# A change to a kernel

A Trainium2 kernel in raw Bass. Each change is traced through the code before it is run; then its result is given, and at the end why.

## The inputs

From the reference program:

~~~python
kernel_name = 'mk_dlrm_tower_d1_rec_r8_ae8f63'
~~~

The reference program's inputs, by name, type and shape:

~~~text
dense_ctx: float32 [512, 16]
ids: int32 [512, 27]
tbl_0: float32 [1000, 128]
tbl_1: float32 [125000, 128]
tbl_2: float32 [12500, 128]
tbl_3: float32 [1000, 128]
tbl_4: float32 [12500, 128]
tbl_5: float32 [1250, 128]
tbl_6: float32 [1000, 128]
tbl_7: float32 [12500, 128]
tbl_8: float32 [1250, 128]
tbl_9: float32 [1000, 128]
tbl_10: float32 [1250, 128]
tbl_11: float32 [1250, 128]
tbl_12: float32 [12500, 128]
tbl_13: float32 [12500, 128]
tbl_14: float32 [1000, 128]
tbl_15: float32 [12500, 128]
tbl_16: float32 [1250, 128]
tbl_17: float32 [1000, 128]
tbl_18: float32 [1250, 128]
tbl_19: float32 [12500, 128]
tbl_20: float32 [1000, 128]
tbl_21: float32 [1000, 128]
tbl_22: float32 [12500, 128]
tbl_23: float32 [1000, 128]
tbl_24: float32 [1000, 128]
tbl_25: float32 [1000, 128]
tbl_26: float32 [1000, 128]
W_top1: float32 [367, 512]
b_top1: float32 [512]
W_top2: float32 [512, 256]
b_top2: float32 [256]
W_top3: float32 [256, 1]
~~~

## The kernel

This version passes the check below.

~~~python
from contextlib import ExitStack
import concourse.bass as bass
from concourse import mybir
F32 = mybir.dt.float32
F32R = mybir.dt.float32r
F16 = mybir.dt.float16
I32 = mybir.dt.int32
U32 = mybir.dt.uint32
ALU = mybir.AluOpType
ACT = mybir.ActivationFunctionType
P = 128
DMA = 16
FEATURES = 27
D = 128
LOOKED = [0, 3, 6, 9, 14, 17, 20, 21, 23, 24, 25]
GATHERED = [[1, 2, 4, 5], [7, 8, 10, 11], [12, 13, 15, 16], [18, 19, 22, 26]]
FEATURE_AT = [*LOOKED, *(f for group in GATHERED for f in group)]
CHUNKS = 8
VOCAB = P * CHUNKS
N_LOOK = len(LOOKED)
N_GATHER = FEATURES - N_LOOK
GROUPS = len(GATHERED)
TILES = 4
TURNS = TILES * GROUPS
RING = 2
HIGHS = 3
FIRST_ONEHOTS = 3
ONEHOTS = 12
SIDE = FEATURES - 1
SLOTS = 32
WEIGHTS = SLOTS + SIDE
QUARTERS = 4
STEPS = 8
G_RING = 3
PARTS = [(0, 2), (2, 3), (3, 4)]
WIDEST = 2 * P
def pair_of(i):
    return i * (i - 1) // 2
def turned_by_dve(n):
    return n >= 3 * GROUPS and n % 2 == 0
def turned_before(n, dve):
    return sum(turned_by_dve(x) == dve for x in range(n))
def build(nc, dense_ctx, ids_rows, ids_look, tbl_look, tables, W_top1, b_top1, W_top2, b_top2, W_top3, y):
    batch, n_dense = dense_ctx.shape
    n_in, n_h1 = W_top1.shape
    n_h2 = W_top2.shape[1]
    pairs = pair_of(FEATURES)
    k1 = [(k, min(P, n_in - k)) for k in range(0, n_in, P)]
    m1, m2 = n_h1 // P, n_h2 // P
    half1 = m1 // 2
    parts = [(a * P, b * P) for a, b in PARTS]
    assert n_in == pairs + n_dense and m2 == 2 and m1 == 4 and batch == TILES * P
    with ExitStack() as ctx:
        def sb(name, shape, dt=F32):
            return ctx.enter_context(nc.sbuf_tensor(name, shape, dt))
        def ps(name, shape):
            return ctx.enter_context(nc.psum_tensor(name, shape, F32))
        def sem(name):
            return ctx.enter_context(nc.semaphore(name))
        ident = sb("ident", [P, P])
        ident16 = sb("ident16", [P, P], F16)
        vocab_col = sb("vocab_col", [P, CHUNKS], I32)
        vocab = sb("vocab", [P, CHUNKS])
        ids_all = sb("ids_all", [P, TILES, FEATURES], I32)
        ids_l = sb("ids_l", [N_LOOK, batch], I32)
        ids16 = sb("ids16", [N_LOOK, batch], F16)
        early = sb("early", [P, N_LOOK * CHUNKS * D])
        ids_row = sb("ids_row", [P, RING, batch], F16)
        high = sb("high", [P, HIGHS, CHUNKS, D], F32R)
        low = sb("low", [P, RING, CHUNKS, D], F32R)
        onehot = sb("onehot", [P, ONEHOTS, batch], F32R)
        X = sb("X", [P, 2, N_GATHER, D])
        ET = sb("ET", [P, batch, SLOTS])
        Z = sb("Z", [P, TILES, len(k1) * P])
        ZT = sb("ZT", [P, len(k1), batch])
        h1T = sb("h1T", [P, m1, WIDEST])
        h2T = sb("h2T", [P, m2, WIDEST])
        w1 = sb("w1", [P, len(k1), n_h1])
        w2 = sb("w2", [P, m1, n_h2])
        w3 = sb("w3", [P, m2])
        b1 = sb("b1", [P, m1])
        b2 = sb("b2", [P, m2])
        y_sb = sb("y_sb", [1, batch])
        ps_l = [ps(f"ps_l{i}", [P, 512]) for i in range(2)]
        ps_i = [ps(f"ps_i{i}", [P, 512]) for i in range(2)]
        ps_x = [ps(f"ps_x{i}", [P, 4, P]) for i in range(2)]
        ps_g = [ps(f"ps_g{i}", [P, 512]) for i in range(2)]
        tbl = early[:, 0:N_LOOK * CHUNKS * D].rearrange("v (f c d) -> v f c d", f=N_LOOK, c=CHUNKS)
        G = early[0:SIDE, 0:G_RING * SIDE * P].rearrange("j (t i p) -> j t i p", t=G_RING, i=SIDE)
        ident_zero, ident_ready, ident16_ready = sem("ident_zero"), sem("ident_ready"), sem("ident16_ready")
        numbered, vocab_ready = sem("numbered"), sem("vocab_ready")
        ids_in, look_in, ids16_ready = sem("ids_in"), sem("look_in"), sem("ids16_ready")
        ids_spread, row_ready = sem("ids_spread"), sem("row_ready")
        high_ready, low_ready = sem("high_ready"), sem("low_ready")
        tbl_in = [sem(f"tbl_in{f}") for f in range(N_LOOK)]
        onehot_ready = sem("onehot_ready")
        chunk_done, et_l = sem("chunk_done"), sem("et_l")
        edge_ready = sem("edge_ready")
        x_in = [[sem(f"x_in{b}{g}") for g in range(GROUPS)] for b in range(2)]
        turned = sem("turned")
        et_x_dve, et_x_act = sem("et_x_dve"), sem("et_x_act")
        dense_in, w1_in, w2_in, small_in = sem("dense_in"), sem("w1_in"), sem("w2_in"), sem("small_in")
        dots, g_dve, g_act = sem("dots"), sem("g_dve"), sem("g_act")
        z_laid, z_kept, z_turned, zt_kept = sem("z_laid"), sem("z_kept"), sem("z_turned"), sem("zt_kept")
        h1_done, h1_dve, h1_act = sem("h1_done"), sem("h1_dve"), sem("h1_act")
        h2_done, h2_dve, h2_act = sem("h2_done"), sem("h2_dve"), sem("h2_act")
        y_done, y_kept, y_out = sem("y_done"), sem("y_kept"), sem("y_out")
        block = ctx.enter_context(nc.Block())
        @block.sync
        def _(sp):
            sp.dma_start(ids_l[:, :], ids_look).then_inc(look_in, DMA)
            sp.dma_start(ids_all[:, :, :], ids_rows.rearrange("(t p) f -> p t f", t=TILES)).then_inc(ids_in, DMA)
            for f in range(1, N_LOOK):
                sp.dma_start(tbl[:, f, :, :].rearrange("v c d -> v (c d)"), tbl_look[f, :, :]).then_inc(tbl_in[f], DMA)
            sp.dma_start(Z[:, :, pairs:n_in], dense_ctx.rearrange("(t p) c -> p t c", t=TILES)).then_inc(dense_in, DMA)
            for c, (k, kn) in enumerate(k1):
                sp.dma_start(w1[0:kn, c, :], W_top1[k:k + kn, :]).then_inc(w1_in, DMA)
            sp.dma_start(w2[:, :, :], W_top2.rearrange("(c p) n -> p c n", p=P)).then_inc(w2_in, DMA)
            sp.wait_ge(y_kept, len(PARTS))
            sp.dma_start(y.rearrange("b o -> o b"), y_sb[:, :]).then_inc(y_out, DMA)
            sp.wait_ge(y_out, DMA)
        @block.gpsimd
        def _(pool):
            pool.memset(ident[:, :], 0.0).then_inc(ident_zero, 1)
            pool.iota(vocab_col[:, :], pattern=[[1, CHUNKS]], base=0, channel_multiplier=CHUNKS).then_inc(numbered, 1)
            pool.wait_ge(ident_zero, 1)
            pool.affine_select(out=ident[:, :], in_=ident[:, :], compare_op=ALU.not_equal, fill=1.0,
                               base=0, pattern=[[-1, P]], channel_multiplier=1).then_inc(ident_ready, 1)
            pool.wait_ge(ids_in, DMA)
            for t in range(TILES):
                at = 0
                for g, group in enumerate(GATHERED):
                    if t >= 2:
                        pool.wait_ge(turned, (t - 2) * GROUPS + g + 1)
                    for f in group:
                        pool.indirect_dma_start(
                            out=X[:, t % 2, at, :], out_offset=None, in_=tables[f][:, :],
                            in_offset=bass.IndirectOffsetOnAxis(ap=ids_all[:, t, f:f + 1].bitcast(U32), axis=0),
                        ).then_inc(x_in[t % 2][g], DMA)
                        at += 1
        @block.tensor
        def _(pe):
            def spread_ids(f):
                if f >= 2:
                    pe.wait_ge(row_ready, f - 1)
                pe.matmul(ps_i[f % 2][:, 0:batch], ident16[0:N_LOOK, f:f + 1].to_broadcast([N_LOOK, P]),
                          ids16[:, :], start=True, stop=True).then_inc(ids_spread, 1)
            def look_up(f):
                pe.wait_ge(high_ready, f + 1)
                pe.wait_ge(low_ready, f + 1)
                if f >= 2:
                    pe.wait_ge(et_l, f - 1)
                for c in range(CHUNKS):
                    at = f * CHUNKS + c
                    pe.wait_ge(onehot_ready, at + 1)
                    pe.matmul(ps_l[f % 2][:, 0:batch], high[:, f % HIGHS, c, :], onehot[:, at % ONEHOTS, :],
                              start=(c == 0), stop=False)
                    pe.matmul(ps_l[f % 2][:, 0:batch], low[:, f % RING, c, :], onehot[:, at % ONEHOTS, :],
                              start=False, stop=(c == CHUNKS - 1)).then_inc(chunk_done, 1)
            def turn(n):
                t, g = divmod(n, GROUPS)
                size = len(GATHERED[g])
                at = sum(len(x) for x in GATHERED[:g])
                pe.wait_ge(x_in[t % 2][g], (t // 2 + 1) * DMA * size)
                if n >= 2:
                    if turned_by_dve(n - 2):
                        pe.wait_ge(et_x_dve, turned_before(n - 1, True))
                    else:
                        pe.wait_ge(et_x_act, turned_before(n - 1, False))
                for x in range(size):
                    last = pe.transpose(ps_x[n % 2][:, x, :], X[:, t % 2, at + x, :], ident[:, :])
                last.then_inc(turned, 1)
            def products(t, r):
                e = t * QUARTERS + r
                if r == 0:
                    if t == 0:
                        pe.wait_ge(et_l, N_LOOK)
                        pe.wait_ge(edge_ready, 2)
                    if turned_before((t + 1) * GROUPS, True):
                        pe.wait_ge(et_x_dve, turned_before((t + 1) * GROUPS, True))
                    pe.wait_ge(et_x_act, turned_before((t + 1) * GROUPS, False))
                if e >= 2:
                    pe.wait_ge(g_dve, 2 * (e - 1))
                    pe.wait_ge(g_act, 2 * (e - 1))
                for n in range(STEPS):
                    for h in range(2):
                        first = t * P + 64 * h + 2 * (r * STEPS + n)
                        two = ET[:, first:first + 2, :]
                        last = pe.matmul(ps_g[e % 2][64 * h:64 * h + WEIGHTS, n * 2 * SIDE:(n + 1) * 2 * SIDE],
                                         two.rearrange("d s f -> d (s f)")[:, 0:WEIGHTS], two[:, :, 1:FEATURES],
                                         start=True, stop=True)
                last.then_inc(dots, 1)
            def lay(t):
                pe.wait_ge(g_dve, 2 * QUARTERS * (t + 1))
                pe.wait_ge(g_act, 2 * QUARTERS * (t + 1))
                if t:
                    pe.wait_ge(z_kept, t)
                for i in range(1, FEATURES):
                    last = pe.transpose(ps_i[0][:, pair_of(i):pair_of(i + 1)], G[0:i, t % G_RING, i - 1, :],
                                        ident[0:i, 0:i])
                last.then_inc(z_laid, 1)
            def turn_z(t):
                pe.wait_ge(z_kept, t + 1)
                if t == 0:
                    pe.wait_ge(dense_in, DMA)
                else:
                    pe.wait_ge(zt_kept, t)
                for c, (k, kn) in enumerate(k1):
                    last = pe.transpose(ps_i[1][:, c * P:(c + 1) * P], Z[:, t, k:k + P], ident[:, :])
                last.then_inc(z_turned, 1)
            def first_layer(n):
                start, end = parts[n]
                w = end - start
                pe.wait_ge(zt_kept, end // P)
                if n == 0:
                    pe.wait_ge(w1_in, len(k1) * DMA)
                else:
                    pe.wait_ge(h2_act, n)
                for m in range(m1):
                    if n and m == half1:
                        pe.wait_ge(y_kept, n)
                    for c, (k, kn) in enumerate(k1):
                        last = pe.matmul(ps_l[m // half1][:, (m % half1) * w:(m % half1 + 1) * w],
                                         w1[0:kn, c, m * P:(m + 1) * P], ZT[0:kn, c, start:end],
                                         start=(c == 0), stop=(c == len(k1) - 1))
                    if m % half1 == half1 - 1:
                        last.then_inc(h1_done, 1)
            def second_layer(n):
                start, end = parts[n]
                w = end - start
                if n == 0:
                    pe.wait_ge(w2_in, DMA)
                pe.wait_ge(h1_act, (n + 1) * half1)
                for m in range(m2):
                    for c in range(m1):
                        if m == 0 and c == half1:
                            pe.wait_ge(h1_dve, (n + 1) * half1)
                        last = pe.matmul(ps_l[m][:, 0:w], w2[:, c, m * P:(m + 1) * P], h1T[:, c, 0:w],
                                         start=(c == 0), stop=(c == m1 - 1))
                    last.then_inc(h2_done, 1)
            def third_layer(n):
                start, end = parts[n]
                w = end - start
                if n == 0:
                    pe.wait_ge(small_in, 3 * DMA)
                pe.wait_ge(h2_act, n + 1)
                pe.wait_ge(h2_dve, n + 1)
                for c in range(m2):
                    last = pe.matmul(ps_l[1][0:1, WIDEST:WIDEST + w], w3[:, c:c + 1], h2T[:, c, 0:w],
                                     start=(c == 0), stop=(c == m2 - 1))
                last.then_inc(y_done, 1)
            pe.wait_ge(ident16_ready, 1)
            pe.wait_ge(ids16_ready, 1)
            spread_ids(0)
            spread_ids(1)
            pe.wait_ge(ident_ready, 1)
            look_up(0)
            spread_ids(2)
            turn(0)
            look_up(1)
            spread_ids(3)
            look_up(2)
            spread_ids(4)
            turn(1)
            look_up(3)
            spread_ids(5)
            turn(2)
            look_up(4)
            spread_ids(6)
            turn(3)
            look_up(5)
            spread_ids(7)
            look_up(6)
            spread_ids(8)
            turn(4)
            look_up(7)
            spread_ids(9)
            turn(5)
            look_up(8)
            spread_ids(10)
            turn(6)
            look_up(9)
            look_up(10)
            turn(7)
            products(0, 0)
            products(0, 1)
            products(0, 2)
            products(0, 3)
            turn(8)
            products(1, 0)
            lay(0)
            products(1, 1)
            turn_z(0)
            products(1, 2)
            turn(9)
            products(1, 3)
            turn(10)
            lay(1)
            turn_z(1)
            first_layer(0)
            turn(11)
            second_layer(0)
            turn(12)
            products(2, 0)
            products(2, 1)
            third_layer(0)
            products(2, 2)
            turn(13)
            products(2, 3)
            lay(2)
            turn(14)
            turn_z(2)
            first_layer(1)
            turn(15)
            products(3, 0)
            products(3, 1)
            second_layer(1)
            products(3, 2)
            products(3, 3)
            third_layer(1)
            lay(3)
            turn_z(3)
            first_layer(2)
            second_layer(2)
            third_layer(2)
        def et_part(n):
            t, g = divmod(n, GROUPS)
            size = len(GATHERED[g])
            at = N_LOOK + sum(len(x) for x in GATHERED[:g])
            return ET[:, t * P:(t + 1) * P, at:at + size], ps_x[n % 2][:, 0:size, :].rearrange("d f p -> d p f")
        def g_part(t, r, q):
            first = 32 * q + r * STEPS
            bank = ps_g[(t * QUARTERS + r) % 2][32 * q:32 * q + SIDE, 0:STEPS * 2 * SIDE]
            bank = bank.rearrange("j (p s i) -> j s i p", s=2, i=SIDE)
            return G[:, t % G_RING, :, first:first + STEPS], bank[:, q % 2, :, :]
        @block.vector
        def _(dve):
            def subtract(f):
                dve.wait_ge(high_ready, f + 1)
                if f >= RING:
                    dve.wait_ge(chunk_done, (f - RING + 1) * CHUNKS)
                dve.tensor_tensor(low[:, f % RING, :, :].rearrange("v c d -> v (c d)"),
                                  tbl[:, f, :, :].rearrange("v c d -> v (c d)"),
                                  high[:, f % HIGHS, :, :].rearrange("v c d -> v (c d)").bitcast(F32),
                                  ALU.subtract).then_inc(low_ready, 1)
            def make_onehot(f, first, end):
                dve.wait_ge(row_ready, f + 1)
                for c in range(first, end):
                    at = f * CHUNKS + c
                    if at >= ONEHOTS:
                        dve.wait_ge(chunk_done, at - ONEHOTS + 1)
                    dve.tensor_scalar(onehot[:, at % ONEHOTS, :], ids_row[:, f % RING, :], vocab[:, c:c + 1], None,
                                      ALU.is_equal).then_inc(onehot_ready, 1)
            def keep_turned(n):
                dve.wait_ge(turned, n + 1)
                dve.tensor_copy(*et_part(n)).then_inc(et_x_dve, 1)
            def keep_products(t, r):
                dve.wait_ge(dots, t * QUARTERS + r + 1)
                if r == 0 and t >= G_RING:
                    dve.wait_ge(z_laid, t - G_RING + 1)
                for q in range(2):
                    dve.tensor_copy(*g_part(t, r, q)).then_inc(g_dve, 1)
            def keep_z(t):
                dve.wait_ge(z_laid, t + 1)
                dve.tensor_copy(Z[:, t, 0:pairs], ps_i[0][:, 0:pairs]).then_inc(z_kept, 1)
            def keep_h1(n):
                w = parts[n][1] - parts[n][0]
                dve.wait_ge(h1_done, n * 2 + 2)
                if n:
                    dve.wait_ge(h2_done, m2 * n)
                for m in range(half1, m1):
                    dve.tensor_scalar(h1T[:, m, 0:w], ps_l[1][:, (m - half1) * w:(m - half1 + 1) * w],
                                      b1[:, m:m + 1], 0.0, ALU.add, ALU.max).then_inc(h1_dve, 1)
            def keep_h2(n):
                w = parts[n][1] - parts[n][0]
                dve.wait_ge(h2_done, n * m2 + 2)
                if n:
                    dve.wait_ge(y_done, n)
                dve.tensor_scalar(h2T[:, 1, 0:w], ps_l[1][:, 0:w], b2[:, 1:2], 0.0, ALU.add, ALU.max).then_inc(h2_dve, 1)
            def keep_y(n):
                start, end = parts[n]
                dve.wait_ge(y_done, n + 1)
                dve.tensor_copy(y_sb[:, start:end], ps_l[1][0:1, WIDEST:WIDEST + end - start]).then_inc(y_kept, 1)
            dve.memset(Z[:, :, n_in:len(k1) * P], 0.0).then_inc(edge_ready, 1)
            dve.memset(ET[:, 0:batch:2, FEATURES:SLOTS], 0.0).then_inc(edge_ready, 1)
            dve.wait_ge(ident_ready, 1)
            dve.tensor_copy(ident16[:, :], ident[:, :]).then_inc(ident16_ready, 1)
            dve.wait_ge(look_in, DMA)
            dve.tensor_copy(ids16[:, :], ids_l[:, :]).then_inc(ids16_ready, 1)
            dve.wait_ge(vocab_ready, 1)
            make_onehot(0, 0, FIRST_ONEHOTS)
            subtract(0)
            make_onehot(0, FIRST_ONEHOTS, CHUNKS)
            for f in range(1, N_LOOK):
                subtract(f)
                make_onehot(f, 0, CHUNKS)
            dve.wait_ge(small_in, 3 * DMA)
            keep_products(0, 0)
            keep_products(0, 1)
            keep_products(0, 2)
            keep_products(0, 3)
            keep_products(1, 0)
            keep_z(0)
            keep_products(1, 1)
            keep_products(1, 2)
            keep_products(1, 3)
            keep_z(1)
            keep_h1(0)
            keep_h2(0)
            keep_turned(12)
            keep_products(2, 0)
            keep_products(2, 1)
            keep_y(0)
            keep_products(2, 2)
            keep_products(2, 3)
            keep_z(2)
            keep_turned(14)
            keep_h1(1)
            keep_products(3, 0)
            keep_products(3, 1)
            keep_h2(1)
            keep_products(3, 2)
            keep_products(3, 3)
            keep_y(1)
            keep_z(3)
            keep_h1(2)
            keep_h2(2)
            keep_y(2)
        @block.scalar
        def _(act):
            def keep_row(f):
                act.wait_ge(ids_spread, f + 1)
                if f >= RING:
                    act.wait_ge(onehot_ready, (f - RING + 1) * CHUNKS)
                act.copy(ids_row[:, f % RING, :], ps_i[f % 2][:, 0:batch]).then_inc(row_ready, 1)
            def keep_high(f):
                act.wait_ge(tbl_in[f], DMA)
                if f >= HIGHS:
                    act.wait_ge(chunk_done, (f - HIGHS + 1) * CHUNKS)
                act.copy(high[:, f % HIGHS, :, :].rearrange("v c d -> v (c d)"),
                         tbl[:, f, :, :].rearrange("v c d -> v (c d)")).then_inc(high_ready, 1)
            def keep_looked_up(f):
                act.wait_ge(chunk_done, (f + 1) * CHUNKS)
                act.copy(ET[:, :, f], ps_l[f % 2][:, 0:batch]).then_inc(et_l, 1)
            def keep_turned(n):
                act.wait_ge(turned, n + 1)
                act.copy(*et_part(n)).then_inc(et_x_act, 1)
            def keep_products(t, r):
                act.wait_ge(dots, t * QUARTERS + r + 1)
                if r == 0 and t >= G_RING:
                    act.wait_ge(z_laid, t - G_RING + 1)
                for q in range(2, 4):
                    act.copy(*g_part(t, r, q)).then_inc(g_act, 1)
            def keep_zt(t):
                act.wait_ge(z_turned, t + 1)
                act.copy(ZT[:, :, t * P:(t + 1) * P],
                         ps_i[1][:, 0:len(k1) * P].rearrange("z (c p) -> z c p", c=len(k1))).then_inc(zt_kept, 1)
            def keep_h1(n):
                w = parts[n][1] - parts[n][0]
                act.wait_ge(h1_done, n * 2 + 1)
                if n:
                    act.wait_ge(h2_done, m2 * n)
                for m in range(half1):
                    act.activation(h1T[:, m, 0:w], ps_l[0][:, m * w:(m + 1) * w], ACT.Relu, bias=b1[:, m:m + 1]) \
                       .then_inc(h1_act, 1)
            def keep_h2(n):
                w = parts[n][1] - parts[n][0]
                act.wait_ge(h2_done, n * m2 + 1)
                if n:
                    act.wait_ge(y_done, n)
                act.activation(h2T[:, 0, 0:w], ps_l[0][:, 0:w], ACT.Relu, bias=b2[:, 0:1]).then_inc(h2_act, 1)
            act.dma_start(tbl[:, 0, :, :].rearrange("v c d -> v (c d)"), tbl_look[0, :, :]).then_inc(tbl_in[0], DMA)
            act.wait_ge(numbered, 1)
            act.copy(vocab[:, :], vocab_col[:, :]).then_inc(vocab_ready, 1)
            with nc.allow_non_contiguous_dma(reason="biases and W_top3, one value per partition"):
                act.dma_start(b1[:, :], b_top1.rearrange("(m p) -> p m", p=P)).then_inc(small_in, DMA)
                act.dma_start(b2[:, :], b_top2.rearrange("(m p) -> p m", p=P)).then_inc(small_in, DMA)
                act.dma_start(w3[:, :], W_top3.rearrange("(m p) o -> p (m o)", p=P)).then_inc(small_in, DMA)
            keep_row(0)
            keep_high(0)
            keep_row(1)
            keep_high(1)
            keep_high(2)
            keep_row(2)
            keep_looked_up(0)
            keep_turned(0)
            keep_high(3)
            keep_row(3)
            keep_looked_up(1)
            keep_high(4)
            keep_row(4)
            keep_looked_up(2)
            keep_turned(1)
            keep_high(5)
            keep_row(5)
            keep_looked_up(3)
            keep_turned(2)
            keep_high(6)
            keep_row(6)
            keep_looked_up(4)
            keep_turned(3)
            keep_high(7)
            keep_row(7)
            keep_looked_up(5)
            keep_high(8)
            keep_row(8)
            keep_looked_up(6)
            keep_turned(4)
            keep_high(9)
            keep_row(9)
            keep_looked_up(7)
            keep_turned(5)
            keep_high(10)
            keep_row(10)
            keep_looked_up(8)
            keep_turned(6)
            keep_looked_up(9)
            keep_looked_up(10)
            keep_turned(7)
            act.wait_ge(small_in, 3 * DMA)
            keep_products(0, 0)
            keep_products(0, 1)
            keep_products(0, 2)
            keep_products(0, 3)
            keep_turned(8)
            keep_products(1, 0)
            keep_products(1, 1)
            keep_zt(0)
            keep_products(1, 2)
            keep_turned(9)
            keep_products(1, 3)
            keep_turned(10)
            keep_zt(1)
            keep_h1(0)
            keep_turned(11)
            keep_h2(0)
            keep_products(2, 0)
            keep_products(2, 1)
            keep_products(2, 2)
            keep_turned(13)
            keep_products(2, 3)
            keep_zt(2)
            keep_h1(1)
            keep_turned(15)
            keep_products(3, 0)
            keep_products(3, 1)
            keep_h2(1)
            keep_products(3, 2)
            keep_products(3, 3)
            keep_zt(3)
            keep_h1(2)
            keep_h2(2)
def kernel(**inputs):
    import numpy as np
    import concourse.bacc as bacc
    from concourse import mybir
    from concourse.bass_utils import run_bass_kernel_spmd
    nc = bacc.Bacc("TRN2", target_bir_lowering=False, num_devices=1)
    arrays, aps = {}, {}
    def give(name, value):
        value = np.ascontiguousarray(value)
        arrays[f"in_{name}"] = value
        aps[name] = nc.dram_tensor(f"in_{name}", value.shape, mybir.dt.from_np(value.dtype),
                                   kind="ExternalInput").ap()
        return aps[name]
    ids = np.asarray(inputs["ids"])
    batch = ids.shape[0]
    order = [32 * (2 * (p // 64) + p % 2) + p % 64 // 2 for p in range(P)]
    placed = ids.reshape(TILES, P, FEATURES)[:, order].reshape(batch, FEATURES)
    row_of = []
    for i in range(FEATURES):
        for j in range(i):
            a, b = FEATURE_AT[i], FEATURE_AT[j]
            row_of.append(pair_of(max(a, b)) + min(a, b))
    W1 = np.asarray(inputs["W_top1"])
    row_of.extend(range(len(row_of), W1.shape[0]))
    looked = np.zeros((N_LOOK, VOCAB, D), np.float32)
    for n, f in enumerate(LOOKED):
        table = np.asarray(inputs[f"tbl_{f}"])
        assert table.shape[0] <= VOCAB
        looked[n, :table.shape[0]] = table
    tables = {f: give(f"tbl_{f}", inputs[f"tbl_{f}"]) for group in GATHERED for f in group}
    y = nc.dram_tensor("out_y", (batch, 1), mybir.dt.float32, kind="ExternalOutput").ap()
    build(nc, give("dense_ctx", inputs["dense_ctx"]), give("ids", placed),
          give("ids_look", placed[:, LOOKED].T), give("tbl_look", looked.reshape(N_LOOK, P, CHUNKS * D)), tables,
          give("W_top1", W1[row_of]), give("b_top1", inputs["b_top1"]), give("W_top2", inputs["W_top2"]),
          give("b_top2", inputs["b_top2"]), give("W_top3", inputs["W_top3"]), y)
    result = run_bass_kernel_spmd(nc, [arrays], core_ids=[0])
    return result.results[0]["out_y"]
~~~

## The check

Each version is built for the chip and then run in the instruction-level simulator with its race detector on. The run must end, and the outputs must be finite and agree with the reference within bounds. A version can fail by a data race, a semaphore race, a deadlock, NaN or inf, wrong values, a read of memory that it has not written, or a refusal by the build. The simulator fills memory that was never written with NaN and refuses most reads of bytes that still belong to an earlier tile. The race detector takes semaphore waits and drains, with what follows from them, as order. Queue order serves between TensorE's matmuls and transposes, except in the row-tile case below; on another engine it does not order a compute instruction's write after an earlier compute instruction's read, whatever the distance. It also counts as data races, when nothing orders them, two engines on one PSUM bank and 32-partition quadrant, reads included; two matmuls from different row tiles of one tiling mode into one bank and quadrant; and two Pool instructions in which different Q7 cores both read or both write the same 16 partitions, the cores being counted from each operand's start partition. A wait on an engine's compute instruction covers its earlier compute instructions. Most reads of SBUF or PSUM bytes last written under another tensor's name are refused, padding included.

## Change 1, to the kernel above

~~~diff
--- before.py
+++ after.py
@@ -25,6 +25,7 @@
 RING = 2
 HIGHS = 3
 FIRST_ONEHOTS = 3
+COMPARED = CHUNKS - 1
 ONEHOTS = 12
 SIDE = FEATURES - 1
 SLOTS = 32
@@ -69,6 +70,7 @@
         high = sb("high", [P, HIGHS, CHUNKS, D], F32R)
         low = sb("low", [P, RING, CHUNKS, D], F32R)
         onehot = sb("onehot", [P, ONEHOTS, batch], F32R)
+        distance = sb("distance", [P, batch], F16)
         X = sb("X", [P, 2, N_GATHER, D])
         ET = sb("ET", [P, batch, SLOTS])
         Z = sb("Z", [P, TILES, len(k1) * P])
@@ -93,7 +95,7 @@
         ids_spread, row_ready = sem("ids_spread"), sem("row_ready")
         high_ready, low_ready = sem("high_ready"), sem("low_ready")
         tbl_in = [sem(f"tbl_in{f}") for f in range(N_LOOK)]
-        onehot_ready = sem("onehot_ready")
+        onehot_ready, distance_ready, onehot_act = sem("onehot_ready"), sem("distance_ready"), sem("onehot_act")
         chunk_done, et_l = sem("chunk_done"), sem("et_l")
         edge_ready = sem("edge_ready")
         x_in = [[sem(f"x_in{b}{g}") for g in range(GROUPS)] for b in range(2)]
@@ -152,7 +154,10 @@
                     pe.wait_ge(et_l, f - 1)
                 for c in range(CHUNKS):
                     at = f * CHUNKS + c
-                    pe.wait_ge(onehot_ready, at + 1)
+                    if c < COMPARED:
+                        pe.wait_ge(onehot_ready, f * COMPARED + c + 1)
+                    else:
+                        pe.wait_ge(onehot_act, f + 1)
                     pe.matmul(ps_l[f % 2][:, 0:batch], high[:, f % HIGHS, c, :], onehot[:, at % ONEHOTS, :],
                               start=(c == 0), stop=False)
                     pe.matmul(ps_l[f % 2][:, 0:batch], low[:, f % RING, c, :], onehot[:, at % ONEHOTS, :],
@@ -390,10 +395,10 @@
             dve.wait_ge(vocab_ready, 1)
             make_onehot(0, 0, FIRST_ONEHOTS)
             subtract(0)
-            make_onehot(0, FIRST_ONEHOTS, CHUNKS)
+            make_onehot(0, FIRST_ONEHOTS, COMPARED)
             for f in range(1, N_LOOK):
                 subtract(f)
-                make_onehot(f, 0, CHUNKS)
+                make_onehot(f, 0, COMPARED)
             dve.wait_ge(small_in, 3 * DMA)
             keep_products(0, 0)
             keep_products(0, 1)
@@ -431,7 +436,7 @@
             def keep_row(f):
                 act.wait_ge(ids_spread, f + 1)
                 if f >= RING:
-                    act.wait_ge(onehot_ready, (f - RING + 1) * CHUNKS)
+                    act.wait_ge(onehot_ready, (f - RING + 1) * COMPARED)
                 act.copy(ids_row[:, f % RING, :], ps_i[f % 2][:, 0:batch]).then_inc(row_ready, 1)
             def keep_high(f):
                 act.wait_ge(tbl_in[f], DMA)
@@ -439,6 +444,15 @@
                     act.wait_ge(chunk_done, (f - HIGHS + 1) * CHUNKS)
                 act.copy(high[:, f % HIGHS, :, :].rearrange("v c d -> v (c d)"),
                          tbl[:, f, :, :].rearrange("v c d -> v (c d)")).then_inc(high_ready, 1)
+            def last_onehot(f):
+                at = f * CHUNKS + COMPARED
+                act.activation(distance[:, :], ids_row[:, f % RING, :], ACT.Abs, bias=vocab[:, COMPARED:CHUNKS],
+                               scale=-1.0).then_inc(distance_ready, 1)
+                act.wait_ge(distance_ready, f + 1)
+                if at >= ONEHOTS:
+                    act.wait_ge(chunk_done, at - ONEHOTS + 1)
+                act.activation(onehot[:, at % ONEHOTS, :], distance[:, :], ACT.Relu, bias=1.0, scale=-1.0) \
+                   .then_inc(onehot_act, 1)
             def keep_looked_up(f):
                 act.wait_ge(chunk_done, (f + 1) * CHUNKS)
                 act.copy(ET[:, :, f], ps_l[f % 2][:, 0:batch]).then_inc(et_l, 1)
@@ -480,40 +494,51 @@
             keep_high(0)
             keep_row(1)
             keep_high(1)
+            last_onehot(0)
             keep_high(2)
             keep_row(2)
+            last_onehot(1)
             keep_looked_up(0)
             keep_turned(0)
             keep_high(3)
             keep_row(3)
+            last_onehot(2)
             keep_looked_up(1)
             keep_high(4)
             keep_row(4)
+            last_onehot(3)
             keep_looked_up(2)
             keep_turned(1)
             keep_high(5)
             keep_row(5)
+            last_onehot(4)
             keep_looked_up(3)
             keep_turned(2)
             keep_high(6)
             keep_row(6)
+            last_onehot(5)
             keep_looked_up(4)
             keep_turned(3)
             keep_high(7)
             keep_row(7)
+            last_onehot(6)
             keep_looked_up(5)
             keep_high(8)
             keep_row(8)
+            last_onehot(7)
             keep_looked_up(6)
             keep_turned(4)
             keep_high(9)
             keep_row(9)
+            last_onehot(8)
             keep_looked_up(7)
             keep_turned(5)
             keep_high(10)
             keep_row(10)
+            last_onehot(9)
             keep_looked_up(8)
             keep_turned(6)
+            last_onehot(10)
             keep_looked_up(9)
             keep_looked_up(10)
             keep_turned(7)
~~~

### Trace

1. Hunks in order.
 - `COMPARED = CHUNKS - 1`, which is 7.
 - New SBUF tensor `distance`, [128, 512] F16, 1024 bytes per partition, one slot.
 - New semaphores `distance_ready` and `onehot_act`.
 - `look_up`: chunks 0..6 wait on `onehot_ready` at `f*7+c+1`; chunk 7 waits on `onehot_act` at f+1.
 - The vector queue makes chunks 0..6 only.
 - `keep_row` waits on `onehot_ready` at `(f-1)*7`.
 - New `last_onehot(f)`: two ScalarE activations. One reads `ids_row` and `vocab` and writes `distance`; the other reads `distance` and writes an `onehot` slot.
 - Eleven calls are placed in the scalar queue.

2. Space. With three chunks in `k1` the bytes per partition are: ident, ident16, vocab_col, vocab and ids_all 1264; ids_l 2048; ids16 1024; early 45056; ids_row 2048; high 12288; low 8192; onehot 24576; X 16384; ET 65536; Z 6144; ZT 6144; h1T 4096; h2T 2048; w1 6144; w2 4096; w3, b1 and b2 32; y_sb 2048. The sum is 209168, and 210192 with `distance`. The Trainium skill's SBUF page gives about 208 KiB usable, so about 2,600 bytes remain, which small padding does not use up. Four chunks would make 215312 before the change, over that figure, so the passing build implies three. Space closes.

3. Values. `vocab[p, 7]` is 8p+7, at most 1023, and the ids are below 1024. The first activation gives |vocab - id|, an integer up to 1023, exact in F16. The second gives relu(1 - distance): 1 at distance 0 and 0 from distance 1 on. That is the same one-hot as `is_equal`. By the Trainium skill's ScalarE page, Abs and Relu are among the cheap functions that every table set carries. `vocab[:, 7:8]` is a legal [128,1] pointer bias; 1.0 is a constant bias. The output in F32R from ScalarE has the form of `keep_high`. Values close.

4. Counts on `onehot_ready`. The vector queue gives 7 per feature: f=0 ends at 7, f=5 at 42, f=10 at 77. `look_up(5)` chunk 6 waits for 5*7+6+1 = 42, and `look_up(10)` chunk 6 for 77. `keep_row(2)` waits for 7 and `keep_row(10)` for 63. Each equals the feature's last vector comparison. `onehot_act` reaches f+1 after `last_onehot(f)`. Each new semaphore has one incrementing engine. Counts close.

5. Reuse of `onehot` slots. f=1: at=15, slot 3, `act.wait_ge(chunk_done, 4)` covers the matmuls on chunk 3. f=10: at=87, slot 3, wait 76 covers chunk 75. The vector queue's at=19 takes slot 7 after `chunk_done` 8, the matmuls of the ScalarE-made chunk 7. The slots close.

6. Can the queues block? `last_onehot(0)` needs nothing from `look_up`. `keep_row(2)` waits for `ids_spread` 3, issued after `look_up(0)`, which needs `onehot_act` 1; `last_onehot(0)` comes before `keep_row(2)`. Middle: `keep_row(6)` needs `look_up(4)`, so `onehot_act` 5, and `last_onehot(4)` is earlier. Last: `last_onehot(10)` waits for `chunk_done` 76, four chunks of `look_up(9)`. Those need `et_l` 8 from `keep_looked_up(7)`, earlier on the queue, and `turn(6)` needs only `keep_turned(4)`. No cycle.

7. Is `ids_row` overwritten under the new ScalarE read? `keep_row(f+2)` writes slot f%2. Between the two stands `act.wait_ge(distance_ready, f + 1)`, met only when the reading activation has completed: f=0 before `keep_row(2)`, f=8 before `keep_row(10)`. That closes the overwrite.

8. Is what `last_onehot(0)` reads already complete? The scalar queue holds: copy to `vocab` (inc `vocab_ready`), `keep_row(0)` (inc `row_ready`), `keep_high(0)`, `keep_row(1)`, `keep_high(1)`, then the Abs activation. The waits between are `ids_spread` 1 and 2 and `tbl_in[0]` and `tbl_in[1]`. `ids_spread` 1 and 2 come from `spread_ids(0)` and `spread_ids(1)`, whose f<2 skips `row_ready`. They depend on `ids16_ready`, which the vector queue gives before its own `wait_ge(vocab_ready, 1)`. So no wait by ScalarE covers either its `vocab` write or its `ids_row[:, 0, :]` write before reading them. The Trainium skill's VectorE page measures a stale same-engine read after write with no semaphore, and a ScalarE accumulator result used as the next op's scale likewise. Under the check's rule of waits and drains this is an unordered pair. For f=1 the earlier self-wait on `distance_ready` 1 covers `keep_row(1)`; the later features follow the same way.

9. Is `distance` overwritten while the previous Relu still reads it? For f=1..9, `keep_row(f+1)` stands before `last_onehot(f)` and waits for `ids_spread` f+2. That matmul follows `look_up(f-1)`, whose chunk 7 waited for `onehot_act` f. So the previous read is covered: f=1 by `ids_spread` 3, f=5 by 7, f=9 by 11.

10. f=10 has no `keep_row(11)`. After the Relu of `last_onehot(9)` come `keep_looked_up(8)` (wait `chunk_done` 72), `keep_turned(6)` (wait `turned` 7), then the Abs write of `last_onehot(10)`. `chunk_done` 72 is the end of `look_up(8)`, which needs only `onehot_act` 9. `turn(6)` precedes `look_up(9)`; it waits for `et_x_act` 5, given by `keep_turned(4)`, earlier than `last_onehot(9)`. Nothing ScalarE has awaited implies `onehot_act` 10. The wait for `chunk_done` 76 stands after the Abs write and also covers only four chunks of `look_up(9)`. The single `distance` tensor is therefore written after an earlier read with nothing but queue order, which the check does not count on ScalarE.

11. Weighing. Counts, slots, values and space hold, and no cycle exists. The first fault met is the unordered read of `vocab` and `ids_row` in `last_onehot(0)`. Independently of how the detector treats that read after write, the write of `distance` in `last_onehot(10)` against the Relu read of `last_onehot(9)` falls under its stated write-after-read rule on every schedule. Both are data races in SBUF, so a data-race report is the forecast.

Verdict before the run: it fails with a data race (chance of passing: 4 in 100).

### Result

The version failed with a data race.

~~~text
RaceCondition: Single-core race (core 0)
READ(ids_row) without proper synchronization with prior op WRITE(ids_row) which is Activation instruction #6, but this READ is only synchronized with Activation instructions through #0.
Prior Instruction I-1500 : ACT TensorCopy wait:S[ids_spread]>=1 out=[dt.float16@ids_row_set:[[1024, 128], [1, 512]]] in=[dt.float32@ps_i0_set:[[512, 128], [1, 512]]]  update:S[row_ready]++1
Current Instruction I-1507 : ACT Activation out=[dt.float16@distance_set:[[512, 128], [1, 512]]] in=[dt.float16@ids_row_set:[[1024, 128], [1, 512]], dt.float32@vocab_set+7:[[8, 128], [1, 1]], -1, 0] func=ActivationFunctionType.Abs  update:S[distance_ready]++1
~~~

## Trying a fix

Step 8 found it: I-1500, Activation instruction #6, is `keep_row(0)`; I-1507 is the Abs in `last_onehot(0)`, synchronized only through #0. A repair is a self-wait on `row_ready` there, and on `onehot_act` for step 10's `distance` overwrite; inside `last_onehot`, both precede the Abs.

~~~diff
--- before.py
+++ after.py
@@ -447,4 +447,8 @@
             def last_onehot(f):
                 at = f * CHUNKS + COMPARED
+                if f:
+                    act.wait_ge(onehot_act, f)
+                else:
+                    act.wait_ge(row_ready, 1)
                 act.activation(distance[:, :], ids_row[:, f % RING, :], ACT.Abs, bias=vocab[:, COMPARED:CHUNKS],
                                scale=-1.0).then_inc(distance_ready, 1)
~~~

`row_ready` 1 covers `keep_row(0)` and the earlier `vocab` copy. For later features `onehot_act` f covers the previous Relu's read of `distance` and, ahead of it on the queue, `keep_row(f)`. Every awaited increment comes from an earlier ScalarE instruction, so no cycle arises, and space and counts are unchanged. The remaining risk is a fault that the first report hid, in the Relu's constant bias or the values; steps 3 to 6 weigh against that. Chance of passing: 91 in 100.

The patched version passed the check.

The run confirms that the patched version passes with the chunk-7 one-hots still on ScalarE; it was not run on a chip. The patch cures the reported race and, by the code, step 10's. A wait on `high_ready` 2, from `keep_high(1)`, would cover the same two writes, so `row_ready` is one choice and not the only repair. For f=1 to 9 the `onehot_act` wait repeats order that step 9 already found. Of the two waits only the one on `row_ready` stands ahead of the reported read, so the run bears that one out; that the wait on `onehot_act` is needed at f=10 rests on the code.

## Why change 1 failed

The rule is the check's: waits and drains give order, and the run shows that ScalarE's queue order alone does not for this pair. Before the change only VectorE read `ids_row`, behind `dve.wait_ge(row_ready, f + 1)`. For `distance`, queue order does not put a write after an earlier read.

Whether a chip is harmed is unclear. The Trainium skill's VectorE page measures stale same-engine reads between consecutive ops, and on VectorE one intervening op removes them. Here `keep_high(0)`, `keep_row(1)` and `keep_high(1)` intervene on ScalarE.

The trace in hindsight. The forecast of a data race was right, and steps 8 and 10 decided it. Step 8 named the reported pair; the message also settles the doubt in step 11 about how the detector treats a read after write on ScalarE. Step 10's `distance` rewrite was not reported; by the code it stands in the failing version, and the patched version closes it with `act.wait_ge(onehot_act, f)` at f=10. The `vocab` read was not reported either; the patched version covers it by the wait for `row_ready` 1.

To carry over. When work moves onto the engine that produces its inputs, check that this engine's own waits or drains, with what follows from them through other engines, order each producing instruction before the first read, since the waits in the old consumer's queue do not carry over by themselves. Check the last call of a reused scratch tensor separately, where neighbouring calls that ordered it earlier are missing.
